# A change to a kernel

A Trainium2 kernel in raw Bass. Each change is traced through the code before it is run; then its result is given, and at the end why.

## The inputs

From the reference program:

~~~python
kernel_name = 'mk_xattn_ffn_d2_seqx_r4_8812b3'
~~~

The reference program's inputs, by name, type and shape:

~~~text
x: float32 [4, 512, 512]
ctx_1024: float32 [4, 512, 256]
L0_xattn_in_proj_w: float32 [512, 256]
L0_xattn_conv_w: float32 [512, 4]
L0_xattn_conv_b: float32 [512]
L0_xattn_x_proj_w: float32 [48, 512]
L0_xattn_dt_proj_w: float32 [512, 16]
L0_xattn_dt_proj_b: float32 [512]
L0_xattn_A_log: float32 [512, 16]
L0_xattn_D: float32 [512]
L0_ffn_router_w: float32 [512, 8]
L0_ffn_gate_w: float32 [8, 512, 512]
L0_ffn_up_w: float32 [8, 512, 512]
L0_ffn_down_w: float32 [8, 512, 512]
L0_ffn_shared_gate_w: float32 [512, 512]
L0_ffn_shared_up_w: float32 [512, 512]
L0_ffn_shared_down_w: float32 [512, 512]
L1_xattn_in_proj_w: float32 [512, 256]
L1_xattn_conv_w: float32 [512, 1, 4]
L1_xattn_conv_b: float32 [512]
L1_xattn_x_proj_w: float32 [48, 512]
L1_xattn_dt_proj_w: float32 [512, 16]
L1_xattn_dt_proj_b: float32 [512]
L1_xattn_A_log: float32 [512, 16]
L1_xattn_D: float32 [512]
L1_ffn_gate_w: float32 [8, 512]
L1_ffn_shared_gate_w: float32 [1, 512]
L1_ffn_shared_gate_up_w: float32 [2816, 512]
L1_ffn_shared_down_w: float32 [512, 1408]
L1_ffn_w13: float32 [8, 704, 512]
L1_ffn_w2: float32 [8, 512, 352]
~~~

## The kernel

This version passes the check below. Parts that the changes do not touch are left out, as marked.

~~~python
from contextlib import ExitStack
import concourse.bass as bass
from concourse import mybir
F32 = mybir.dt.float32
I32 = mybir.dt.int32
U32 = mybir.dt.uint32
ALU = mybir.AluOpType
ACT = mybir.ActivationFunctionType
AX = mybir.AxisListType.X
P = 128
B, L, D = 4, 512, 512
T = B * L // P
NJ = D // P
DC = 256 // P
NS, NR, NTAP = 16, 16, 4
E = 8
DK = D // P
FS = 1408
SUB, FSUB = 4, FS // 4
NCHUNK = FS // P
# ... lines 21 to 23 left out
        self.F = (512, 352)[k]
        self.choices = (1, 2)[k]
        self.chunks = [(f, min(P, self.F - f)) for f in range(0, self.F, P)]
# ... lines 27 to 29 left out
        self.NL = (E, E + 1)[k]
def at_least(eng, sem, n):
    if not (isinstance(n, int) and n <= 0):
        eng.wait_ge(sem, n)
def in_pairs(eng, n, body):
    body(0, 0)
    body(1, 1)
    with eng.Fori(1, n // 2 - 1) as i:
        body(i * 2, 0)
        body(i * 2 + 1, 1)
    body(n - 2, 0)
    body(n - 1, 1)
# ... lines 42 to 46 left out
class Chain:
    def __init__(self, eng, sem, per=0, turn=0, base=0):
        self.eng, self.sem, self.n, self.turn, self.per, self.base = eng, sem, 0, turn, per, base
# ... lines 50 to 55 left out
def program(nc, x, ctxT, mix, moe0, moe1, out):
    ctx = ExitStack()
    with ctx:
        def sb(name, shape, dt=F32):
            return ctx.enter_context(nc.sbuf_tensor(name, shape, dt))
        held = []
        def sem(name):
            held.append(nc.alloc_semaphore(name=name))
            return held[-1]
        def clear_semaphores():
            nc.all_engine_barrier()
            nc.clear_and_free_semaphores(held)
            nc.all_engine_barrier()
            held.clear()
        def dram(name, shape, dt=F32):
            return nc.dram_tensor(name, shape, dt, kind="Internal").ap()
        X = sb("X", [P, T, D])
        Y = sb("Y", [P, T, L])
        big = sb("big", [P, DK * 2 * FS + NCHUNK * D])
# ... lines 75 to 79 left out
        W = sb("W", [P, 12 * 512])
# ... lines 81 to 85 left out
        zb = [W[:, 512 * i:512 * (i + 1)] for i in range(2)]
        zth = [W[:, 1024 + 512 * i:1024 + 512 * (i + 1)] for i in range(2)]
        vb = [W[:, 2048 + 512 * i:2048 + 512 * (i + 1)] for i in range(4)]
        dtwT = sb("dtwT", [P, D])
        xds = sb("xds", [P, B, L])
        cw = sb("cw", [P, NJ, NTAP])
        cbias = sb("cbias", [P, NJ])
# ... lines 93 to 99 stand in the diff
        du = [wk(2), wk(3)]
        dBu = [wk(4), wk(5)]
# ... lines 102 to 108 stand in the diff
        zero = wk(0)
        slot = sb("slot", [P, 2, T], I32)
        wgt = sb("wgt", [P, 3, T])
        eid = sb("eid", [1, 40], I32)
        bank = [ctx.enter_context(nc.psum_tensor(f"bank{i}", [P, 512], F32)) for i in range(8)]
        bc_d = dram("bc_d", [2 * B, 32, L])
        sh_d = dram("sh_d", [T, P, D])
        moes = [Moe(0), Moe(1)]
# ... lines 117 to 119 left out
        def stage_setup():
            s_x, s_z, s_c, s_zero = sem("x_in"), sem("const_set"), sem("const_done"), sem("zeroed")
            with nc.Block() as block:
                @block.sync
                def _(sp):
                    sp.dma_start(X[:, :, :], x.rearrange("(t p) d -> p t d", p=P)).then_inc(s_x, 16)
                    sp.wait_ge(s_z, 2)
                    for k in range(2):
                        n = moes[k].tiles
                        sp.dma_start(xs_d[k].rearrange("(t p) d -> p t d", p=P),
                                     zero.unsqueeze(1).broadcast_to([P, n, D])).then_inc(s_zero, 16)
                    sp.wait_ge(s_x, 16)
                    sp.wait_ge(s_zero, 32)
                @block.gpsimd
                def _(pool):
                    nc.gpsimd.memset(ident[:, :], 0.0).then_inc(s_z, 1)
# ... lines 136 to 141 stand in the diff
                    pool.wait_ge(s_c, 1)
        def stage_proj(k):
            m = mix[k]
            n = f"p{k}_"
            w_in, ctx_in = sem(n + "weights_in"), sem(n + "ctx_in")
            xp_done, xpad_done, conv_done = sem(n + "xp_done"), sem(n + "xpad_done"), sem(n + "conv_done")
            th_done, u_done, xd_done, xds_done = sem(n + "th_done"), sem(n + "u_done"), sem(n + "xd_done"), sem(n + "xds_done")
            bc_out, chain, expa, pad0 = sem(n + "bc_out"), sem(n + "chain"), sem(n + "exp_a"), sem(n + "pad0")
            XP, XD = [bank[0], bank[1]], bank[2]
            with nc.Block() as block:
                @block.sync
                def _(sp):
                    sp.dma_start(winT, m["in_proj"].rearrange("(c p) e -> p c e", p=P)).then_inc(w_in, 16)
                    sp.dma_start(cx, ctxT.rearrange("b (c p) l -> p b c l", p=P)).then_inc(ctx_in, 16)
                    sp.dma_start(xprT, m["x_proj"].rearrange("(j p) r -> p j r", p=P)).then_inc(w_in, 16)
                    sp.wait_ge(pad0, 4)
                    sp.dma_start(dtwT[0:NR, :], m["dt_proj"]).then_inc(w_in, 16)
                    sp.dma_start(cw[:, :, :], m["conv_w"].rearrange("(j p) w -> p j w", p=P)).then_inc(w_in, 16)
# ... lines 160 to 168 left out
                def _(pe):
# ... lines 170 to 177 left out
                    def batch(b):
                        for j in range(NJ):
                            at_least(pe, xpad_done, b * NJ + j - 1)
                            for c in range(DC):
                                last = nc.tensor.matmul(XP[j % 2][:, :], winT[:, c, j * P:(j + 1) * P], cx[:, b, c, :],
# ... lines 183 to 189 left out
                def _(pool):
                    nc.gpsimd.memset(dtwT[:, :], 0.0).then_inc(pad0, 1)
                    nc.gpsimd.memset(xds[:, :, :], 0.0).then_inc(pad0, 1)
# ... lines 193 to 212 left out
                def _(dve):
# ... lines 214 to 222 left out
                    def batch(b):
# ... lines 224 to 228 left out
                        for j in range(NJ):
# ... lines 230 to 233 left out
                            for w in range(1, NTAP):
                                ins = nc.vector.scalar_tensor_tensor(cv[j % 2], xpad[j % 2][:, w:w + L], cw[:, j, w:w + 1],
# ... lines 236 to 238 left out
                            ins.then_inc(conv_done, 1)
# ... lines 240 to 244 left out
        def scan_stage(k, side, pair):
            n = f"s{k}_"
            B_in, C_in = [sem(n + f"B_in{c}") for c in range(4)], [sem(n + f"C_in{c}") for c in range(4)]
            dt_done, pre_read, t_done, sp_l = sem(n + "dt_done"), sem(n + "dt_read"), sem(n + "exp_done"), sem(n + "log_done")
            poly_done, delta_done, du_done = sem(n + "poly_done"), sem(n + "delta_done"), sem(n + "du_done")
            dA_done, dBu_done, scan_done, hC_done = sem(n + "dA_done"), sem(n + "dBu_done"), sem(n + "scan_done"), sem(n + "hC_done")
            sum_done, y_done, picked, tmp_done = sem(n + "sum_done"), sem(n + "y_done"), sem(n + "picked"), sem(n + "tmp_done")
            H, YS = bank[0:4], bank[4]
# ... lines 253 to 258 stand in the diff
                    if ring[(v - d) % sums] == ring[v]:
                        return d
            def nxt(b, j):
                if isinstance(b, int) and b * NJ + j == B * NJ - 1:
                    return None
                return (b, j + 1) if j < NJ - 1 else (b + 1, 0)
            def loads(sp):
                def chunk(b, c):
                    src = bc_d[b + k * B]
                    sp.dma_start(Bb[:, 4 * c:4 * c + 4, :], src[4 * c:4 * c + 4, :].partition_broadcast(P)).then_inc(B_in[c], 16)
                    sp.dma_start(Cb[:, 4 * c:4 * c + 4, :], src[NS + 4 * c:NS + 4 * c + 4, :].partition_broadcast(P)).then_inc(C_in[c], 16)
# ... lines 270 to 314 left out
            def scalar(act):
# ... lines 316 to 335 left out
                def batch(b):
                    for j in range(NJ):
                        for i in range(NS):
# ... lines 339 to 342 left out
                            nc.scalar.activation(H[i % 4][:, :], delta[j % 2], ACT.Exp,
                                                 scale=An[:, j, i:i + 1]).then_inc(dA_done, 1)
                            if y_at + 3 <= i <= y_at + 5 and nxt(b, j):
                                prep(*nxt(b, j), i - y_at - 3)
                            side.step("act", act, b, j * NS + i)
                in_batches(act, batch)
                side.after("act", act)
            def pool_du(pool, b, j):
                g = b * NJ + j
                pool.wait_ge(delta_done, g + 1)
# ... lines 353 to 358 stand in the diff
                            s = b * 64 + j * 16 + i
                            if j == 0 and i % 4 == 0:
# ... lines 361 to 366 stand in the diff
                                pool_du(pool, *nxt(b, j))
                            side.step("pool", pool, b, j * NS + i)
                in_batches(pool, batch)
                side.after("pool", pool)
            def dve_poly(dve, b, j):
                dve.wait_ge(sp_l, b * NJ + j + 1)
                nc.vector.scalar_tensor_tensor(poly, poly, 13.0 / 16.0, expo, ALU.add, ALU.mult).then_inc(poly_done, 1)
            def dve_pick(j):
                nc.vector.copy_predicated(logp, du[j % 2].bitcast(U32), poly).then_inc(picked, 1)
            def dve_delta(dve, b, j):
                dve.wait_ge(picked, b * NJ + j + 1)
                nc.vector.tensor_tensor(delta[j % 2], logp, delta[j % 2], ALU.add).then_inc(delta_done, 1)
            def dve_hC(dve, b, j, i):
# ... lines 380 to 384 left out
                if i % per == 0:
                    at_least(dve, sum_done, g * sums + v - before(v) + 1)
                    nc.vector.tensor_tensor(hC[ring[v]], H[i % 4][:, :], Cb[:, i, :], ALU.mult).then_inc(hC_done, 1)
                else:
                    at_least(dve, hC_done, s - 1)
                    nc.vector.tensor_tensor(hC[2], H[i % 4][:, :], Cb[:, i, :], ALU.mult).then_inc(tmp_done, 1)
                    dve.wait_ge(tmp_done, g * sums + v + 1)
                    dve.wait_ge(hC_done, s)
                    nc.vector.tensor_tensor(hC[ring[v]], hC[ring[v]], hC[2], ALU.add).then_inc(hC_done, 1)
            def dve_y(dve, b, j):
                g = b * NJ + j
                dve.wait_ge(sum_done, (g + 1) * sums)
                nc.vector.scalar_tensor_tensor(Y[:, g, :], Y[:, g, :], dsk[:, j:j + 1], YS[:, :],
                                               ALU.mult, ALU.add).then_inc(y_done, 1)
            def vector(dve):
                dve_poly(dve, 0, 0)
# ... lines 401 to 412 stand in the diff
                            dve.wait_ge(dBu_done, s + 1)
                            nc.vector.tensor_tensor_scan(H[i % 4][:, :], H[i % 4][:, :], dBu[i % 2], 0.0,
                                                         ALU.mult, ALU.add).then_inc(scan_done, 1)
                            if i:
                                dve_hC(dve, b, j, i - 1)
                            elif not start:
                                dve_hC(dve, *last_group, NS - 1)
                            if i == y_at and not (isinstance(b, int) and b * NJ + j == 0):
# ... lines 421 to 438 left out
        def stage_stats(name):
            chain, ve, sd, rs = sem(name + "chain"), sem(name + "var_eps"), sem(name + "sqrt"), sem(name + "rstd")
# ... lines 441 to 453 left out
                def _(act):
                    act.wait_ge(ve, 1)
                    nc.scalar.activation(rstdx[:, :, 0], rstd[:, :, 0], ACT.Sqrt).then_inc(sd, 1)
        def stage_gate(k):
            n = f"g{k}_"
            z_done, th_done, g_done, v_done = sem(n + "z_done"), sem(n + "th_done"), sem(n + "g_done"), sem(n + "v_done")
            tr_done, x_done = sem(n + "tr_done"), sem(n + "x_done")
            with nc.Block() as block:
# ... lines 462 to 482 left out
                def _(act):
                    def batch(b):
                        for j in range(NJ):
                            t = b * NJ + j
                            act.wait_ge(z_done, t + 1)
                            at_least(act, g_done, t - 1)
                            nc.scalar.activation(zth[j % 2], zb[j % 2], ACT.Tanh).then_inc(th_done, 1)
                    in_batches(act, batch)
                @block.tensor
                def _(pe):
                    def batch(b):
                        pe.wait_ge(v_done, (b + 1) * NJ)
                        for i in range(NJ):
                            t = b * NJ + i
                            at_least(pe, x_done, t - 1)
                            for j in range(NJ):
                                last = nc.tensor.transpose(bank[i % 2][:, j * P:(j + 1) * P], vb[j][:, i * P:(i + 1) * P], ident[:, :])
                            last.then_inc(tr_done, 1)
                    in_batches(pe, batch)
        xn = [wk(0), wk(1)]
        xT = [wk(2), wk(3)]
# ... lines 504 to 511 stand in the diff
            if k == 0:
                return [W[:, 2048 * i:2048 * (i + 1)].rearrange("p (c f) -> p c f", c=DK) for i in range(3)]
            R = W if q == 0 else Y[:, :, :].rearrange("p t l -> p (t l)")
            gu = R[:, 0:DK * 2 * F].rearrange("p (c f) -> p c f", c=DK)
            dn = R[:, DK * 2 * F:DK * 2 * F + 3 * D].rearrange("p (c n) -> p c n", c=3)
            return [gu[:, :, 0:F], gu[:, :, F:2 * F], dn]
        def expert_sems(n):
            names = ("xn_done xtr_done xT_done g_done u_done s_done h_done htr_done hT_done d_done yo_done "
                     "y_out lg_done lg_read chain").split()
            return {a: sem(n + a) for a in names}
        def pe_transpose_x(pe, S, t, q, xn_step=1):
            pe.wait_ge(S["xn_done"], (t + 1) * xn_step) if xn_step == 1 else pe.wait_ge(S["xn_in"][q], (t - q) * 8 + 16)
            at_least(pe, S["xT_done"], t)
            for c in range(DK):
                last = nc.tensor.transpose(TX[:, c * P:(c + 1) * P], xn[q][:, c * P:(c + 1) * P], ident[:, :])
            last.then_inc(S["xtr_done"], 1)
        def pe_logits(pe, S, t, q, NL):
            at_least(pe, S["lg_read"], t)
            for c in range(DK):
                last = nc.tensor.matmul(LGB[:, 0:NL], xT[q][:, c * P:(c + 1) * P], rw[:, c * NL:(c + 1) * NL],
                                        start=c == 0, stop=c == DK - 1)
            last.then_inc(S["lg_done"], 1)
        def act_copy_xT(act, S, t, q):
            act.wait_ge(S["xtr_done"], t + 1)
            at_least(act, S["u_done"], t - 1)
            nc.scalar.copy(xT[q], TX[:, :]).then_inc(S["xT_done"], 1)
        def act_tanh(act, S, t, q, F):
            act.wait_ge(S["g_done"], t + 1)
            at_least(act, S["htr_done"], t - 1)
            nc.scalar.activation(sg[q][:, 0:F], G_[q][:, 0:F], ACT.Tanh, scale=0.5).then_inc(S["s_done"], 1)
        def dve_h(dve, S, t, q, F):
            dve.wait_ge(S["s_done"], t + 1)
            nc.vector.scalar_tensor_tensor(sg[q][:, 0:F], sg[q][:, 0:F], 1.0, G_[q][:, 0:F], ALU.add,
                                           ALU.mult).then_inc(S["chain"], 1)
            dve.wait_ge(S["chain"], t + 1)
            dve.wait_ge(S["u_done"], t + 1)
            nc.vector.scalar_tensor_tensor(sg[q][:, 0:F], sg[q][:, 0:F], 0.5, U_[q][:, 0:F], ALU.mult,
                                           ALU.mult).then_inc(S["h_done"], 1)
        def pe_gate_up(pe, S, t, q, w, F):
            pe.wait_ge(S["xT_done"], t + 1)
            at_least(pe, S["h_done"], t - 1)
            for dst, wm, done in ((G_[q], w[0], "g_done"), (U_[q], w[1], "u_done")):
                if "w_in" in S:
                    pe.wait_ge(*S["w_in"](t, q, done))
                for c in range(DK):
                    last = nc.tensor.matmul(dst[:, 0:F], xT[q][:, c * P:(c + 1) * P], wm[:, c, :],
                                            start=c == 0, stop=c == DK - 1)
                last.then_inc(S[done], 1)
        def pe_down(pe, S, t, q, w, chunks):
            pe.wait_ge(S["h_done"], t + 1)
            at_least(pe, S["hT_done"], t)
            for c, (f0, fn) in enumerate(chunks):
                last = nc.tensor.transpose(TH[0:fn, c * P:(c + 1) * P], sg[q][:, f0:f0 + fn], ident[:, :])
# ... lines 565 to 569 left out
            for c, (f0, fn) in enumerate(chunks):
                last = nc.tensor.matmul(YD[:, :], hT[q][0:fn, c * P:(c + 1) * P], w[2][0:fn, c, :],
                                        start=c == 0, stop=c == len(chunks) - 1)
            last.then_inc(S["d_done"], 1)
        def act_copy_hT(act, S, t, q, chunks):
            act.wait_ge(S["htr_done"], t + 1)
# ... lines 576 to 578 left out
            ins = nc.scalar.copy(hT[q][:, 0:n], TH[:, 0:n])
            if len(full) < len(chunks):
                fn = chunks[-1][1]
                ins.then_inc(S["hT_part"], 1)
                ins = nc.scalar.copy(hT[q][0:fn, n:n + P], TH[0:fn, n:n + P])
                act.wait_ge(S["hT_part"], t + 1)
            ins.then_inc(S["hT_done"], 1)
        def act_copy_y(act, S, t, q):
            act.wait_ge(S["d_done"], t + 1)
            at_least(act, S["y_out"][q], (t - q) * 8)
            nc.scalar.copy(yo[q], YD[:, :]).then_inc(S["yo_done"], 1)
        def is_last(t, n):
# ... lines 591 to 661 stand in the diff
            w_in = sem("f1_weights_in")
            NL = E + 1
            yf = Y[:, :, :].rearrange("p t l -> p (t l)")
            hF = [yf[:, FS * q:FS * (q + 1)] for q in range(2)]
            hFT = [yf[:, FS * (2 + q):FS * (3 + q)] for q in range(2)]
            parts = [(0, 4), (4, 4), (8, 3)]
            with nc.Block() as block:
                @block.sync
                def _(sp):
                    sp.dma_start(rw[:, 0:DK * NL].rearrange("p (c e) -> p c e", c=DK), w["router"].rearrange("(c p) e -> p c e", p=P)).then_inc(w_in, 16)
                    sp.dma_start(sgu, w["shared_gate_up"].rearrange("(c p) f -> p c f", p=P)).then_inc(w_in, 16)
                    sp.dma_start(sdw, w["shared_down"].rearrange("(c p) n -> p c n", p=P)).then_inc(w_in, 16)
                    def body(t, q):
                        sp.wait_ge(S["yo_done"], t + 1)
                        sp.dma_start(sh_d[t], yo[q]).then_inc(S["y_out"][q], 16)
# ... lines 677 to 680 left out
                def _(dve):
                    def norm(t, q):
                        at_least(dve, S["xtr_done"], t - 1)
                        nc.vector.tensor_scalar(xn[q], X[:, t, :], mv[:, t, 0:1], rstd[:, t, 0:1],
                                                ALU.subtract, ALU.mult).then_inc(S["xn_done"], 1)
                    def body(t, q):
# ... lines 687 to 701 left out
                        nc.vector.tensor_copy(lg[:, t, 0:NL], LGB[:, 0:NL]).then_inc(S["lg_read"], 1)
# ... lines 703 to 705 left out
                    def copy_xT(t, q):
                        act.wait_ge(S["xtr_done"], t + 1)
                        at_least(act, S["lg_done"], t - 1)
                        nc.scalar.copy(xT[q], TX[:, :]).then_inc(S["xT_done"], 1)
# ... lines 710 to 772 left out
        def stage_route(k):
            M = moes[k]
# ... lines 775 to 800 left out
                def _(pool):
                    nc.gpsimd.iota(revi, pattern=[[0, T], [-1, E]], base=E, channel_multiplier=0).then_inc(io, 1)
                    nc.gpsimd.memset(ones, 1.0).then_inc(io, 1)
                    nc.gpsimd.memset(below, 1.0).then_inc(io, 1)
                    pool.wait_ge(io, 3)
                    nc.gpsimd.affine_select(out=below, in_=below, compare_op=ALU.is_gt, fill=0.0,
                                            base=0, pattern=[[1, P]], channel_multiplier=-1).then_inc(io, 1)
                    nc.gpsimd.iota(tili, pattern=[[1, NT], [0, E]], base=0, channel_multiplier=0).then_inc(io, 1)
                @block.tensor
                def _(pe):
                    pe.wait_ge(io, 5)
                    pe.wait_ge(pfx, 1)
                    nc.tensor.matmul(bank[0][:, 0:TE], below, ohs, start=True, stop=True)
                    nc.tensor.matmul(bank[1][:, 0:TE], ones, ohs, start=True, stop=True).then_inc(pfx, 1)
                @block.scalar
                def _(act):
                    act.wait_ge(ex, 1)
                    nc.scalar.activation(exb, exb, ACT.Exp).then_inc(ex, 1)
# ... lines 819 to 890 left out
            xn_done, sc_out, ex, ex2 = sem(n + "xn_done"), [sem(n + f"scattered{q}") for q in range(2)], sem(n + "exp"), sem(n + "sig")
# ... lines 892 to 895 left out
                    def body(t, q):
                        at_least(dve, sc_out[q], (t - q) * 8 * NC)
                        nc.vector.tensor_scalar(xn[q], X[:, t, :], mv[:, t, 0:1], scale[:, t, 0:1],
                                                ALU.subtract, ALU.mult).then_inc(xn_done, 1)
# ... lines 900 to 908 left out
                    def _(act):
                        nc.scalar.activation(wgt[:, 2, :], lg[:, :, E], ACT.Exp, scale=-1.0).then_inc(ex, 1)
# ... lines 911 to 921 left out
        def stage_experts(k, w):
            M = moes[k]
            N, F, chunks, NB = M.tiles, M.F, M.chunks, M.sets
            S = expert_sems(f"e{k}_")
            S["y_out"] = [sem(f"e{k}_y_out{q}") for q in range(2)]
# ... lines 927 to 938 left out
            with nc.Block() as block:
# ... lines 940 to 947 left out
                        sp.dma_start(WS[q][0], w["gate"][e].rearrange("(c p) f -> p c f", p=P)).then_inc(wsem["g"][q % NB], 16)
# ... lines 949 to 961 left out
                def _(pool):
                    def body(t, q):
                        pool.wait_ge(S["yo_done"], t + 1)
                        pool.dma_start(ys_v[t], yo[q]).then_inc(S["y_out"][q], 16)
                    in_pairs(pool, N, body)
                    for q in range(2):
                        pool.wait_ge(S["y_out"][q], 8 * N)
                @block.vector
                def _(dve):
                    in_pairs(dve, N, lambda t, q: dve_h(dve, S, t, q, F))
                @block.scalar
                def _(act):
                    def body(t, q):
# ... lines 975 to 987 left out
                def _(pe):
                    def body(t, q):
# ... lines 990 to 993 left out
                        pe_gate_up(pe, S, t, q, WS[q], F)
                        if not is_first(t):
                            pe_down(pe, S, t - 1, 1 - q, WS[1 - q], chunks)
                        if is_last(t, N):
                            pe_down(pe, S, t, q, WS[q], chunks)
                    in_pairs(pe, N, body)
        class Nothing:
            def before(self, name, eng):
# ... lines 1002 to 1009 stand in the diff
                self.per = self.N // B
                assert self.per * B == self.N and self.per % 2 == 0
                names = "xT_done xtr_done g_done s_done h1_done u_done h_done htr_done hT_done d_done yo_done y_out g_in u_in d_in"
                self.S = {a: sem(f"e{k}_" + a) for a in names.split()}
                self.x_in = [sem(f"e{k}_x_in{q}") for q in range(2)]
                self.xs = xs_d[k].rearrange("(t p) d -> t p d", p=P)
# ... lines 1016 to 1020 left out
            def step(self, name, eng, b, n):
                steps = NJ * NS
                for p in range(n * self.per * self.PIECES // steps, (n + 1) * self.per * self.PIECES // steps):
                    f = p // self.PIECES
                    {"sp": self.sync, "pe": self.tensor, "act": self.scalar, "dve": self.vector,
                     "pool": self.nothing}[name](eng, b * self.per + f, f % 2, p % self.PIECES)
            def nothing(self, eng, t, q, m):
                pass
            def before(self, name, eng):
# ... lines 1030 to 1038 left out
            def after(self, name, eng):
                for t in (self.N, self.N + 1):
                    for m in range(self.PIECES):
                        {"sp": self.sync, "pe": self.tensor, "act": self.scalar, "dve": self.vector,
                         "pool": self.nothing}[name](eng, t, t % 2, m)
                if name == "sp":
                    eng.wait_ge(self.S["y_out"], 16 * self.N)
# ... lines 1046 to 1053 left out
            def sync(self, sp, t, q, m):
                S, N = self.S, self.N
# ... lines 1056 to 1073 left out
            def tensor(self, pe, t, q, m):
                S, N = self.S, self.N
# ... lines 1076 to 1108 left out
            def copy_xT(self, act, t, q):
                act.wait_ge(self.S["xtr_done"], t + 1)
                at_least(act, self.S["u_done"], t - 1)
                nc.scalar.copy(self.xT[q], self.TB[:, :]).then_inc(self.S["xT_done"], 1)
            def scalar(self, act, t, q, m):
                S, N = self.S, self.N
# ... lines 1115 to 1128 left out
            def vector(self, dve, t, q, m):
                S, N = self.S, self.N
                if m == 9 and self.has(t, 0, N):
                    dve.wait_ge(S["s_done"], t + 1)
                    nc.vector.scalar_tensor_tensor(self.sg, self.sg, 1.0, self.G[:, :], ALU.add, ALU.mult).then_inc(S["h1_done"], 1)
# ... lines 1134 to 1136 left out
                    nc.vector.scalar_tensor_tensor(self.sg, self.sg, 0.5, self.U[:, :], ALU.mult, ALU.mult).then_inc(S["h_done"], 1)
        def stage_combine(k):
# ... lines 1139 to 1142 left out
            x_done, ch, o_out = sem(n + "x_done"), sem(n + "chain"), sem(n + "out")
            buf = [[W[:, 512 * (3 * q + i):512 * (3 * q + i + 1)] for i in range(3)] for q in range(2)]
            o_v = out.rearrange("(t p) d -> t p d", p=P)
            with nc.Block() as block:
# ... lines 1147 to 1159 left out
                def _(pool):
                    for t in range(T):
                        at_least(pool, x_done, t - 1)
                        for c in range(NC):
                            nc.gpsimd.indirect_dma_start(
                                out=buf[t % 2][1 + c], out_offset=None, in_=ys_d[k][:, :],
                                in_offset=bass.IndirectOffsetOnAxis(ap=slot[:, c, t:t + 1].bitcast(U32), axis=0)).then_inc(ga_in[t % 2], 16)
                @block.vector
                def _(dve):
                    link = Chain(dve, ch)
                    for t in range(T):
# ... lines 1171 to 1173 left out
                        if k == 0:
                            link(nc.vector.tensor_tensor(xt, xt, buf[q][0], ALU.add))
                            dve.wait_ge(ga_in[q], (t // 2 + 1) * 16)
                            nc.vector.tensor_tensor(xt, xt, buf[q][1], ALU.add).then_inc(x_done, 1)
                        else:
                            link(nc.vector.scalar_tensor_tensor(xt, buf[q][0], wgt[:, 2, t:t + 1], xt, ALU.mult, ALU.add))
                            dve.wait_ge(ga_in[q], (t // 2 + 1) * 32)
                            link(nc.vector.scalar_tensor_tensor(xt, buf[q][1], wgt[:, 0, t:t + 1], xt, ALU.mult, ALU.add))
# ... lines 1182 to 1192 stand in the diff
        stage_proj(1)
        scan_stage(1, Experts(0, moe0), pair=True)
        clear_semaphores()
        stage_combine(0)
        stage_stats("m1_")
        stage_gate(1)
        stage_stats("n1_")
        stage_shared1(moe1)
        clear_semaphores()
# ... lines 1202 to 1205 left out
        clear_semaphores()
def kernel(**inputs):
# ... lines 1208 to 1235 left out
    moe0 = {
# ... lines 1237 to 1242 left out
    F = w13.shape[2] // 2
# ... lines 1244 to 1254 left out
~~~

## The check

Each version is built for the chip and then run in the instruction-level simulator with its race detector on. The run must end, and the outputs must be finite and agree with the reference within bounds. A version can fail by a data race, a semaphore race, a deadlock, NaN or inf, wrong values, a read of memory that it has not written, or a refusal by the build. The simulator fills memory that was never written with NaN and refuses most reads of bytes that still belong to an earlier tile.

## Change 1, to the kernel above

~~~diff
--- before.py
+++ after.py
@@ -93,7 +93,7 @@
         dtb = sb("dtb", [P, NJ])
         dsk = sb("dsk", [P, NJ])
         An = sb("An", [P, NJ, NS])
-        work = sb("work", [P, 19 * 512])
+        work = sb("work", [P, 20 * 512])
         def wk(i):
             return work[:, 512 * i:512 * (i + 1)]
         delta = [wk(0), wk(1)]
@@ -102,7 +102,10 @@
         hC = [wk(6 + i) for i in range(3)]
         expo, logp, poly = wk(9), wk(10), wk(11)
         mv = sb("mv", [P, T, 2])
-        bst = wk(0)[:, 0:12].rearrange("p (q s) -> p q s", q=2)
+        bst = sb("bst", [P, 2, 6])
+        mvr = sb("mvr", [P, NJ, 2])
+        ve = sb("ve", [P, NJ])
+        powers = sb("powers", [P, 2])
         rstd = sb("rstd", [P, T, 1])
         rstdx = sb("rstdx", [P, T, 1])
         ident = sb("ident", [P, P])
@@ -136,6 +139,8 @@
                     nc.gpsimd.memset(zero, 0.0).then_inc(s_z, 1)
                     nc.gpsimd.memset(pbias[:, 0:1], -0.75 * 3.0 ** -0.5)
                     nc.gpsimd.memset(pbias[:, 1:2], 2.0 ** -7)
+                    nc.gpsimd.memset(powers[:, 0:1], 1e-5)
+                    nc.gpsimd.memset(powers[:, 1:2], -0.5)
                     pool.wait_ge(s_z, 2)
                     nc.gpsimd.affine_select(out=ident[:, :], in_=ident[:, :], compare_op=ALU.not_equal, fill=1.0,
                                             base=0, pattern=[[-1, P]], channel_multiplier=1).then_inc(s_c, 1)
@@ -253,6 +258,7 @@
             per = 2 if pair else 1
             sums = NS // per
             y_at = 2 if pair else 1
+            side.y_done = y_done
             ring = [i % 2 for i in range(sums)] if pair else [i % 3 for i in range(NS - 1)] + [1]
             def before(v):
                 for d in range(1, sums + 1):
@@ -353,6 +359,7 @@
                 nc.gpsimd.tensor_tensor(du[j % 2], delta[j % 2], Y[:, g, :], ALU.mult).then_inc(du_done, 1)
             def gpsimd(pool):
                 pool_du(pool, 0, 0)
+                side.before("pool", pool)
                 def batch(b):
                     for j in range(NJ):
                         for i in range(NS):
@@ -361,6 +368,7 @@
                                 pool.wait_ge(B_in[i // 4], (b + 1) * 16)
                             if i == 0:
                                 pool.wait_ge(du_done, b * NJ + j + 1)
+                            side.ahead("pool", pool, b, j * NS + i)
                             at_least(pool, scan_done, s - 1)
                             nc.gpsimd.tensor_tensor(dBu[i % 2], du[j % 2], Bb[:, i, :], ALU.mult).then_inc(dBu_done, 1)
                             if nxt(b, j) and i == 14:
@@ -401,12 +409,14 @@
                 dve.wait_ge(poly_done, 1)
                 dve_pick(0)
                 dve_delta(dve, 0, 0)
+                side.before("dve", dve)
                 def batch(b):
                     for j in range(NJ):
                         for i in range(NS):
                             s = b * 64 + j * 16 + i
                             start = isinstance(b, int) and s == 0
                             last_group = (b, j - 1) if j else (b - 1, NJ - 1)
+                            side.ahead("dve", dve, b, j * NS + i)
                             if i == 11 and nxt(b, j):
                                 dve.wait_ge(poly_done, b * NJ + j + 2)
                             dve.wait_ge(dA_done, s + 1)
@@ -504,8 +514,8 @@
         sg = [wk(4), wk(5)]
         hT = [wk(6), wk(7)]
         yo = [wk(8), xds[:, 0, :]]
-        lg = xds[:, 1, 0:T * (E + 1)].rearrange("p (t e) -> p t e", t=T)
-        rw = xds[:, 1, T * (E + 1):(T + DK) * (E + 1)]
+        lg = sb("lg", [P, T, E + 1])
+        rw = sb("rw", [P, DK * (E + 1)])
         G_, U_, TX, TH, YD, LGB = [bank[0], bank[2]], [bank[1], bank[3]], bank[4], bank[5], bank[6], bank[7]
         def wset(k, q):
             F = moes[k].F
@@ -591,71 +601,6 @@
             return isinstance(t, int) and t == n - 1
         def is_first(t):
             return isinstance(t, int) and t == 0
-        def stage_shared0(w):
-            S = expert_sems("f0_")
-            S["y_out"] = [sem(f"f0_y_out{q}") for q in range(2)]
-            w_in = sem("f0_weights_in")
-            W0 = wset(0, 0)
-            F, chunks, NL = 512, moes[0].chunks, E
-            with nc.Block() as block:
-                @block.sync
-                def _(sp):
-                    sp.dma_start(rw[:, 0:DK * NL].rearrange("p (c e) -> p c e", c=DK), w["router"].rearrange("(c p) e -> p c e", p=P)).then_inc(w_in, 16)
-                    for i, name in enumerate(("shared_gate", "shared_up", "shared_down")):
-                        sp.dma_start(W0[i], w[name].rearrange("(c p) f -> p c f", p=P)).then_inc(w_in, 16)
-                    def body(t, q):
-                        sp.wait_ge(S["yo_done"], t + 1)
-                        sp.dma_start(sh_d[t], yo[q]).then_inc(S["y_out"][q], 16)
-                    in_pairs(sp, T, body)
-                    for q in range(2):
-                        sp.wait_ge(S["y_out"][q], 8 * T)
-                @block.vector
-                def _(dve):
-                    def norm(t, q):
-                        at_least(dve, S["xtr_done"], t - 1)
-                        nc.vector.tensor_scalar(xn[q], X[:, t, :], mv[:, t, 0:1], rstd[:, t, 0:1],
-                                                ALU.subtract, ALU.mult).then_inc(S["xn_done"], 1)
-                    def body(t, q):
-                        if is_first(t):
-                            norm(0, 0)
-                            norm(1, 1)
-                        if not (isinstance(t, int) and t >= T - 2):
-                            norm(t + 2, q)
-                        dve.wait_ge(S["lg_done"], t + 1)
-                        nc.vector.tensor_copy(lg[:, t, 0:NL], LGB[:, 0:NL]).then_inc(S["lg_read"], 1)
-                        dve_h(dve, S, t, q, F)
-                    in_pairs(dve, T, body)
-                @block.scalar
-                def _(act):
-                    def body(t, q):
-                        if is_first(t):
-                            act_copy_xT(act, S, 0, 0)
-                        if not is_last(t, T):
-                            act_copy_xT(act, S, t + 1, 1 - q)
-                        act_tanh(act, S, t, q, F)
-                        if not is_first(t):
-                            act_copy_hT(act, S, t - 1, 1 - q, chunks)
-                            act_copy_y(act, S, t - 1, 1 - q)
-                        if is_last(t, T):
-                            act_copy_hT(act, S, t, q, chunks)
-                            act_copy_y(act, S, t, q)
-                    in_pairs(act, T, body)
-                @block.tensor
-                def _(pe):
-                    pe.wait_ge(w_in, 64)
-                    def body(t, q):
-                        if is_first(t):
-                            pe_transpose_x(pe, S, 0, 0)
-                        if not is_last(t, T):
-                            pe_transpose_x(pe, S, t + 1, 1 - q)
-                        pe.wait_ge(S["xT_done"], t + 1)
-                        pe_logits(pe, S, t, q, NL)
-                        pe_gate_up(pe, S, t, q, W0, F)
-                        if not is_first(t):
-                            pe_down(pe, S, t - 1, 1 - q, W0, chunks)
-                        if is_last(t, T):
-                            pe_down(pe, S, t, q, W0, chunks)
-                    in_pairs(pe, T, body)
         def stage_shared1(w):
             S = expert_sems("f1_")
             S["y_out"] = [sem(f"f1_y_out{q}") for q in range(2)]
@@ -1002,8 +947,244 @@
                 pass
             def step(self, name, eng, b, n):
                 pass
-            after = before
-        class Experts:
+            ahead, after = step, before
+        class Shared(Nothing):
+            START, FRAME, PIECES = 15, 14, 64
+            ADD, ROUND = (8, 9, 11, 12), (7, 8, 10, 11)
+            def __init__(self, w):
+                self.w = w
+                made_by = {"dve": "z_done zg_done v_done x_done st_done mv_done xn_done h1_done h_done lg_read",
+                           "act": "zt_done xT_done s_done hT_done yo_done",
+                           "pe": "vtr_done xtr_done g_done u_done lg_done htr_done d_done",
+                           "pool": "ve_done rstd_done", "sp": "y_out"}
+                self.made_by = {e: v.split() for e, v in made_by.items()}
+                self.S = {a: sem("sh_" + a) for v in self.made_by.values() for a in v}
+                self.w_in = sem("sh_weights_in")
+                self.W0 = wset(0, 0)
+                self.G, self.U, self.TB = bank[5], bank[6], bank[7]
+                self.xn, self.xT, self.sg, self.hT = wk(12), [wk(13), wk(14)], wk(15), wk(16)
+                self.zth, self.yo = self.xn, self.sg
+                self.v = [wk(17), wk(18), wk(19), big[:, 2 * NS * L:2 * NS * L + 512]]
+            def past(self, eng, name, n):
+                eng.wait_ge(self.S[name], n + 1)
+            def before(self, name, eng):
+                for a in self.made_by[name]:
+                    eng.sem_inc(self.S[a], 1)
+                if name == "sp":
+                    eng.dma_start(rw[:, 0:DK * E].rearrange("p (c e) -> p c e", c=DK),
+                                  self.w["router"].rearrange("(c p) e -> p c e", p=P)).then_inc(self.w_in, 16)
+                    for i, m in enumerate(("shared_gate", "shared_up", "shared_down")):
+                        eng.dma_start(self.W0[i], self.w[m].rearrange("(c p) f -> p c f", p=P)).then_inc(self.w_in, 16)
+            def pieces(self, n):
+                span = NJ * NS - self.START
+                k = n - self.START
+                return [divmod(p, self.FRAME) for p in range(k * self.PIECES // span, (k + 1) * self.PIECES // span)] if k >= 0 else []
+            def step(self, name, eng, b, n):
+                last = isinstance(b, int) and b == B
+                if not last or n < NS:
+                    self.gate(name, eng, b, *divmod(n, NS))
+                if isinstance(b, int) and b == 0:
+                    return
+                t0 = b * NJ - NJ
+                run = {"sp": self.sync, "pe": self.tensor, "act": self.scalar, "dve": self.vector, "pool": self.gpsimd}[name]
+                run(eng, b, t0, n, [])
+                run(eng, b, t0, None, self.pieces(n))
+            def ahead(self, name, eng, b, n):
+                if isinstance(b, int) and b == 0:
+                    return
+                t0 = b * NJ - NJ
+                at = self.pieces(n)
+                if name == "dve":
+                    if n == self.ADD[0] + 1:
+                        self.past(eng, "x_done", t0 + 1)
+                    if n == self.ADD[0] + 2:
+                        self.past(eng, "st_done", t0 + 1)
+                    for r, m in at:
+                        if m == 2 and r < NJ - 1:
+                            self.past(eng, "st_done", t0 + r + 2)
+                        if m == 1 and r:
+                            self.past(eng, "lg_done", t0 + r)
+                if name == "pool":
+                    if n == self.ADD[0] + 4:
+                        self.past(eng, "ve_done", t0 + 1)
+                    for r, m in at:
+                        if m == 4 and r < NJ - 1:
+                            self.past(eng, "ve_done", t0 + r + 2)
+            def after(self, name, eng):
+                for n in range(NJ * NS):
+                    self.ahead(name, eng, B, n)
+                    self.step(name, eng, B, n)
+                if name == "sp":
+                    self.past(eng, "y_out", 16 * T)
+            def gate(self, name, eng, b, j, i):
+                first = isinstance(b, int) and b == 0
+                if first and j == 0:
+                    return
+                g, v = b * NJ + (j - 1), self.v[(j - 1) % NJ]
+                i -= 3 if j else 0
+                if name == "dve" and i == 2:
+                    self.past(eng, "vtr_done", b * NJ if j else b * NJ - NJ)
+                    nc.vector.tensor_scalar(v, X[:, g, :], mv[:, g, 0:1], rstdx[:, g, 0:1],
+                                            ALU.subtract, ALU.mult).then_inc(self.S["z_done"], 1)
+                if name == "act" and i == 5:
+                    self.past(eng, "z_done", g + 1)
+                    self.past(eng, "zg_done", g)
+                    if not first:
+                        self.past(eng, "xtr_done", b * NJ - NJ + (j + 1 if j else 0))
+                    nc.scalar.activation(self.zth, v, ACT.Tanh).then_inc(self.S["zt_done"], 1)
+                if name == "dve" and i == 5:
+                    self.past(eng, "zt_done", g + 1)
+                    nc.vector.scalar_tensor_tensor(v, self.zth, 1.0, v, ALU.add, ALU.mult).then_inc(self.S["zg_done"], 1)
+                if name == "dve" and i == 6:
+                    eng.wait_ge(self.y_done, g + 1)
+                    self.past(eng, "zg_done", g + 1)
+                    nc.vector.tensor_tensor(v, v, Y[:, g, :], ALU.mult).then_inc(self.S["v_done"], 1)
+            def bn(self, r, X_t):
+                nc.vector.bn_stats(bst[:, r % 2, :], X_t).then_inc(self.S["st_done"], 1)
+            def vector(self, dve, b, t0, n, at):
+                S, past = self.S, self.past
+                banks = [self.G, self.U, self.TB, self.G]
+                for r in range(NJ):
+                    if n == self.ADD[r]:
+                        past(dve, "vtr_done", t0 + r + 1)
+                        nc.vector.tensor_tensor(X[:, t0 + r, :], X[:, t0 + r, :], banks[r][:, :], ALU.add).then_inc(S["x_done"], 1)
+                if n == self.ADD[0] + 1:
+                    self.bn(0, X[:, t0, :])
+                if n == self.ADD[0] + 2:
+                    nc.vector.bn_aggr(mvr[:, 0, :], bst[:, 0, :]).then_inc(S["mv_done"], 1)
+                if n == self.ADD[0] + 5:
+                    self.norm(dve, b, t0, 0)
+                for r, m in at:
+                    if r < NJ - 1:
+                        if m == 0:
+                            self.bn(r + 1, X[:, t0 + (r + 1), :])
+                        if m == 2:
+                            nc.vector.bn_aggr(mvr[:, r + 1, :], bst[:, (r + 1) % 2, :]).then_inc(S["mv_done"], 1)
+                        if m == 5:
+                            self.norm(dve, b, t0, r + 1)
+                    if r < NJ:
+                        if m == 9:
+                            past(dve, "s_done", t0 + r + 1)
+                            nc.vector.scalar_tensor_tensor(self.sg, self.sg, 1.0, self.G[:, :], ALU.add, ALU.mult).then_inc(S["h1_done"], 1)
+                        if m == 11:
+                            past(dve, "h1_done", t0 + r + 1)
+                            past(dve, "u_done", t0 + r + 1)
+                            nc.vector.scalar_tensor_tensor(self.sg, self.sg, 0.5, self.U[:, :], ALU.mult, ALU.mult).then_inc(S["h_done"], 1)
+                    if m == 1 and r:
+                        nc.vector.tensor_copy(lg[:, t0 + (r - 1), 0:E], self.G[:, 0:E]).then_inc(S["lg_read"], 1)
+            def norm(self, dve, b, t0, r):
+                self.past(dve, "rstd_done", t0 + r + 1)
+                self.past(dve, "xtr_done", t0 + r)
+                self.past(dve, "zg_done", b * NJ + max(r - 1, 0))
+                nc.vector.tensor_scalar(self.xn, X[:, t0 + r, :], mvr[:, r, 0:1], rstd[:, t0 + r, 0:1],
+                                        ALU.subtract, ALU.mult).then_inc(self.S["xn_done"], 1)
+            def gpsimd(self, pool, b, t0, n, at):
+                def root(r, second):
+                    if not second:
+                        self.past(pool, "mv_done", t0 + r + 1)
+                        nc.gpsimd.tensor_tensor(ve[:, r:r + 1], mvr[:, r, 1:2], powers[:, 0:1], ALU.add).then_inc(self.S["ve_done"], 1)
+                    else:
+                        nc.gpsimd.tensor_copy(mv[:, t0 + r, 0:1], mvr[:, r, 0:1])
+                        nc.gpsimd.tensor_tensor(rstd[:, t0 + r, 0:1], ve[:, r:r + 1], powers[:, 1:2], ALU.pow).then_inc(self.S["rstd_done"], 1)
+                if n in (self.ADD[0] + 3, self.ADD[0] + 4):
+                    root(0, n == self.ADD[0] + 4)
+                for r, m in at:
+                    if r < NJ - 1 and m in (2, 4):
+                        root(r + 1, m == 4)
+            def transpose(self, dst, src, done):
+                for c in range(DK):
+                    last = nc.tensor.transpose(dst[:, c * P:(c + 1) * P], src[:, c * P:(c + 1) * P], ident[:, :])
+                last.then_inc(self.S[done], 1)
+            def product(self, dst, at, w, c, done):
+                ins = nc.tensor.matmul(dst[:, :], at[:, c * P:(c + 1) * P], w[:, c, :], start=c == 0, stop=c == DK - 1)
+                if c == DK - 1:
+                    ins.then_inc(self.S[done], 1)
+            def tensor(self, pe, b, t0, n, at):
+                S, past = self.S, self.past
+                for r, (dst, free, count) in enumerate(((self.G, "lg_read", 0), (self.U, "hT_done", 0),
+                                                        (self.TB, "yo_done", 0), (self.G, "x_done", 1))):
+                    if n == self.ROUND[r]:
+                        if r == 0:
+                            past(pe, "v_done", b * NJ)
+                        past(pe, free, t0 + count)
+                        for j in range(NJ):
+                            last = nc.tensor.transpose(dst[:, j * P:(j + 1) * P], self.v[j][:, r * P:(r + 1) * P], ident[:, :])
+                        last.then_inc(S["vtr_done"], 1)
+                if n == self.START - 1:
+                    past(pe, "xn_done", t0 + 1)
+                    past(pe, "x_done", t0 + NJ)
+                    self.transpose(self.TB, self.xn, "xtr_done")
+                for r, m in at:
+                    if m == 0 and r:
+                        past(pe, "h_done", t0 + r)
+                        self.transpose(self.U, self.sg, "htr_done")
+                    if r < NJ:
+                        if m == 1:
+                            pe.wait_ge(self.w_in, 64)
+                            past(pe, "xT_done", t0 + r + 1)
+                        if m == 1 and r:
+                            past(pe, "lg_read", t0 + r)
+                        if 1 <= m <= 4:
+                            self.product(self.G, self.xT[r % 2], self.W0[0], m - 1, "g_done")
+                        if m == 6 and r:
+                            past(pe, "hT_done", t0 + r)
+                        if 6 <= m <= 9:
+                            self.product(self.U, self.xT[r % 2], self.W0[1], m - 6, "u_done")
+                        if m == 11:
+                            past(pe, "h1_done", t0 + r + 1)
+                            for c in range(DK):
+                                last = nc.tensor.matmul(self.G[:, 0:E], self.xT[r % 2][:, c * P:(c + 1) * P],
+                                                        rw[:, c * E:(c + 1) * E], start=c == 0, stop=c == DK - 1)
+                            last.then_inc(S["lg_done"], 1)
+                    if m == 6 and r < NJ - 1:
+                        past(pe, "xn_done", t0 + r + 2)
+                        if r > 1:
+                            past(pe, "yo_done", t0 + r - 1)
+                        self.transpose(self.TB, self.xn, "xtr_done")
+                    d0 = 10 if r < NJ else 4
+                    if d0 <= m < d0 + DK and r:
+                        if m == d0:
+                            past(pe, "hT_done", t0 + r)
+                            past(pe, "xT_done", t0 + min(r + 2, NJ))
+                            past(pe, "yo_done", t0 + r - 1)
+                        self.product(self.TB, self.hT, self.W0[2], m - d0, "d_done")
+            def scalar(self, act, b, t0, n, at):
+                S, past = self.S, self.past
+                def copy_xT(r):
+                    past(act, "xtr_done", t0 + r + 1)
+                    past(act, "lg_done", t0 + max(r - 1, 0))
+                    nc.scalar.copy(self.xT[r % 2], self.TB[:, :]).then_inc(S["xT_done"], 1)
+                def copy_y(r):
+                    past(act, "d_done", t0 + r + 1)
+                    past(act, "htr_done", t0 + min(r + 2, NJ))
+                    nc.scalar.copy(self.yo, self.TB[:, :]).then_inc(S["yo_done"], 1)
+                if n == self.START + 1:
+                    copy_xT(0)
+                for r, m in at:
+                    if m == 3 and 2 <= r < NJ:
+                        copy_y(r - 2)
+                    if (m == 5 if r < NJ else m == 2) and r:
+                        past(act, "htr_done", t0 + r)
+                        past(act, "d_done", t0 + r - 1)
+                        nc.scalar.copy(self.hT, self.U[:, :]).then_inc(S["hT_done"], 1)
+                    if m == 8 and r < NJ:
+                        past(act, "g_done", t0 + r + 1)
+                        past(act, "htr_done", t0 + r)
+                        act.wait_ge(S["y_out"], (t0 + max(r - 1, 0)) * 16 + 1)
+                        nc.scalar.activation(self.sg, self.G[:, :], ACT.Tanh, scale=0.5).then_inc(S["s_done"], 1)
+                    if m == 10 and r < NJ - 1:
+                        copy_xT(r + 1)
+                    if r == NJ and m == 1:
+                        copy_y(NJ - 2)
+                    if r == NJ and m == 7:
+                        act.wait_ge(S["y_out"], (t0 + NJ - 1) * 16 + 1)
+                        copy_y(NJ - 1)
+            def sync(self, sp, b, t0, n, at):
+                for r, m in at:
+                    for tile in ([r - 2] if m == 5 and 2 <= r else []) + ([NJ - 1] if r == NJ and m == 7 else []):
+                        self.past(sp, "yo_done", t0 + tile + 1)
+                        sp.dma_start(sh_d[t0 + tile], self.yo).then_inc(self.S["y_out"], 16)
+        class Experts(Nothing):
             PIECES = 14
             def __init__(self, k, w):
                 self.k, self.w, self.N = k, w, moes[k].tiles
@@ -1182,11 +1363,10 @@
                             nc.vector.scalar_tensor_tensor(xt, buf[q][2], wgt[:, 1, t:t + 1], xt, ALU.mult, ALU.add).then_inc(x_done, 1)
         stage_setup()
         stage_proj(0)
-        scan_stage(0, Nothing(), pair=False)
         stage_stats("m0_")
-        stage_gate(0)
-        stage_stats("n0_")
-        stage_shared0(moe0)
+        clear_semaphores()
+        scan_stage(0, Shared(moe0), pair=False)
+        clear_semaphores()
         stage_route(0)
         stage_scatter(0)
         clear_semaphores()
~~~

### Trace

1. The hunks, in order.
 - `work` grows from 19 to 20 slices of 512 floats.
 - `bst` gets its own tensor; `mvr`, `ve` and `powers` are new.
 - The setup adds two Pool memsets of `powers`.
 - `scan_stage` sets `side.y_done` and adds `side.before` and `side.ahead` on Pool and DVE.
 - `lg` and `rw` leave `xds` for their own tensors.
 - `stage_shared0` is deleted.
 - `Nothing.ahead` is added, and `Shared` is a new class: banks 5 to 7, `wk(12)` to `wk(19)`, the tail of `big`, 21 `sh_` semaphores and `sh_weights_in`. `Experts` now derives from `Nothing`.
 - The driver runs `stage_stats("m0_")`, then the scan with `Shared(moe0)`. The calls `stage_gate(0)`, `stage_stats("n0_")` and `stage_shared0` go.

2. Space. X 32768, Y 32768, `big` 16896 floats = 67584, W 24576, dtwT 2048, xds 8192 and `work` 40960 total 208896 bytes per partition. The printed small tensors add: cw 64, cbias, dtb and dsk 48, An 256, mv 128, bst 48, mvr 32, ve 16, powers 8, rstd and rstdx 128, ident 512, slot 128, wgt 192, eid 160, lg 576, rw 144. That is 2440, so 211336. The Trainium skill's SBUF page gives about 208 KiB usable, 212992. About 1.6 KiB is left; `pbias` and any other allocation in the left-out lines are not sized. No overflow is shown.

3. Does the fourth `v` collide? `big[:, 2 * NS * L:2 * NS * L + 512]` is floats 16384 to 16895, past two 16×512 blocks for `Bb` and `Cb`, and it ends exactly at the size of `big`.

4. `powers`: do readers see it written? The memsets are issued on Pool in setup and the only reads are Pool tensor_tensor in `root`, blocks later. They are ahead of `pool.wait_ge(s_c, 1)` and the block ends. The operands are in SBUF, legal for GpSimd.

5. Semaphore bias. `before` does `eng.sem_inc(self.S[a], 1)` for each name, and `past(name, n)` waits for n + 1. So `past(name, n)` means n real increments. The DVE and Pool calls of `before` are added by the diff; those of the other engines lie in left-out lines.

6. Frames. START 15, FRAME 14, PIECES 64, span 49. Pieces p = 14r + m run over r = 0..3 fully and r = 4 with m = 0..7. Step n = 15 + k runs p from 64k//49 to 64(k+1)//49. So p = 5 (norm of tile 1) falls at n = 19, p = 6 (its transpose) at n = 20, p = 19 (norm of tile 2) at n = 30, p = 33 (norm of tile 3) at n = 41.

7. Gate with ordinary b. For j > 0 the tanh and `zg_done` come at i = 8, so n = 24, 40, 56; for j = 0 they come at n = 5 for group b*4 − 1. `v_done` follows, and PE's first round at n = 7 waits for b*4 of them. `y_done` for that group is issued at i = `y_at` = 1. The order fits.

8. PSUM. Round 0 writes G after `lg_read` t0, U after `hT_done` t0, TB after `yo_done` t0, and round 3 writes G after `x_done` t0 + 1, the add that read round 0. Transposing `xn` into TB at n = 14 waits for all four adds. The scan's printed banks are 0 to 4, so 5 to 7 are separate.

9. `yo` is `sg`. `copy_y(r)` waits `htr_done` t0 + min(r+2, 4), so the transposes that read `sg` are over; the tanh of frame r waits `y_out` for t0 + r − 1 tiles. Only one store is in flight on `y_out`: each later `yo` write follows a wait on the full count. This also avoids the shared-semaphore trouble of the Trainium skill's DMA page.

10. `xn` and `zth` share `wk(12)`. Does something order norm against the gate in both directions? In a middle batch b = 2, t0 = 4, tanh at j = 1 (n = 24) waits `xtr_done` 4 + 2, i.e. tiles 0 and 1 of the batch; tile 1 is transposed at n = 20. The other way, `norm` has `self.past(dve, "zg_done", b * NJ + max(r - 1, 0))`: r = 0 and r = 1 ask 8, r = 2 asks 9, r = 3 asks 10. Group 8 is gated at n = 24 before n = 30; group 9 at n = 40 before n = 41. Both are met.

11. Is the same wait met in the extra pass? `after` runs `self.step(name, eng, B, n)` with b = B = 4, t0 = 12. `step` has `last = isinstance(b, int) and b == B` and `if not last or n < NS:`, so the gate is called only for n < 16, which means j = 0, group 15.

12. Counting `zg_done`: b = 0 gives j = 1, 2, 3, three groups; b = 1, 2, 3 give four each, twelve; b = 4 gives one. That is 16 real increments and 1 from `before`: 17 in all. The name is incremented by no other line of `Shared`.

13. In that pass, norm(0) and norm(1) ask `past(zg_done, 16)`, a wait for 17, which is met. norm(2), at n = 30 through `m == 5`, r = 1, asks `past(zg_done, 4 * 4 + 1)`, a wait for 18. No further gate exists; the group 16 it names would belong to batch 4. The `max` bounds r from below and nothing bounds the count for b = B.

14. DVE is the engine both waiting and the sole producer of `zg_done`, so it stops there. `xn_done` for tile 14 never comes, PE stops at `past(pe, "xn_done", t0 + r + 2)` with r = 1, and Activation and SP then lack `xT_done` and `yo_done`. The block cannot end. The printed text holds every line of `norm`, `gate`, `step` and `after` of `Shared`, so no unseen line supplies the eighteenth increment.

15. Other places. `mvr[:, r]` is reread by norm before its next-batch rewrite on DVE, and `rstd_done` orders Pool's reads. The DVE adds take one PSUM input each. The Pool `pow` is a form whose legality the Trainium skill does not say. None of these shows a certain fault.

16. Weighing. The wait for 18 against a supply of 17 holds on every schedule and is reached in the drain pass after the scan, with nothing found certain before it. The expected end is a hang of DVE inside the first scan's tail.

Verdict before the run: it deadlocks (chance of passing: 4 in 100).

### Result

The version deadlocked.

~~~text
DeadlockException: Deadlock detected!
simulate(): machine quiescent with 30 timeline(s) still parked — deadlock:
  core 0 I-1846: parked on SemWait { wait: SyncWait { sync_type: semaphore, id: 106, ant_name: Some("sh_xn_done"), wait_mode: sem_ge_imm, wait_value: Some(16), wait_reg: None }, receive_overhead_ns: 29 }
  core 0 I-2833: parked on SemWait { wait: SyncWait { sync_type: semaphore, id: 116, ant_name: Some("sh_xtr_done"), wait_mode: sem_ge_imm, wait_value: Some(16), wait_reg: None }, receive_overhead_ns: 4 }
  core 0 I-3583: parked on SemWait { wait: SyncWait { sync_type: semaphore, id: 105, ant_name: Some("sh_mv_done"), wait_mode: sem_ge_imm, wait_value: Some(17), wait_reg: None }, receive_overhead_ns: 35 }
[cut]
~~~

## Trying a fix

Steps 11 to 14 found it. `sh_xn_done` 16 is PE awaiting tile 14, `sh_xtr_done` 16 Activation's `copy_xT(2)`, and `sh_mv_done` 17 Pool's `root(3)`; the rest is cut. In batch B, `norm` must ask only for the existing 16 gated groups.

~~~diff
--- before.py
+++ after.py
@@ -1076,5 +1076,5 @@
                 self.past(dve, "rstd_done", t0 + r + 1)
                 self.past(dve, "xtr_done", t0 + r)
-                self.past(dve, "zg_done", b * NJ + max(r - 1, 0))
+                self.past(dve, "zg_done", b * NJ + (0 if isinstance(b, int) and b == B else max(r - 1, 0)))
                 nc.vector.tensor_scalar(self.xn, X[:, t0 + r, :], mvr[:, r, 0:1], rstd[:, t0 + r, 0:1],
                                         ALU.subtract, ALU.mult).then_inc(self.S["xn_done"], 1)
~~~

In the last pass all four `norm` calls now wait for 17, the whole supply of `zg_done`. No later tanh writes `xn` there, so the last gate's read of `zth` stays ordered before each `norm`. Ordinary batches keep their waits. The other printed counts of the tail, up to `y_out` at 16 * T, balance. A race or hang further on, which this deadlock hid, is the remaining risk. Chance of passing: 88 in 100.

The patched version passed the check.

The pass confirms that the surplus `zg_done` wait was the only fault that this check meets (the patched version was not run on a chip). The patch cures it, and nothing of the change is given up: ordinary batches keep their waits, and in the drain pass no later tanh writes `zth`, so the extra count ordered nothing. The printed code shows no other place that needs the same mend.

## Why change 1 failed

The deciding rule comes from the code: a wait must not exceed the increments supplied. Before the change, the norm shared no buffer with the gate's tanh: `stage_gate(0)` wrote `zth` in `W` in an earlier stage, and `stage_shared0` had no drain pass. A chip would hang too (not run), since the Trainium skill's page on hangs lists unsatisfiable semaphore waits as a cause.

The trace in hindsight. The forecast before the first run was right, by the right cause. Steps 11 to 13 decided it, and they hold.

Step 1 is false: "21 `sh_` semaphores"; the lists hold 10 + 5 + 7 + 2 + 1 = 25, besides `sh_weights_in`. Step 9 is false for r = 0: "for t0 + r − 1 tiles"; `max(r - 1, 0)` makes it t0. Step 14 is false in "Activation and SP then lack `xT_done` and `yo_done`": Activation produces both, and lacks `xtr_done`; SP does lack `yo_done`.

Steps 2 and 5 rested partly on left-out lines. The build reached simulation and the patched version passed, which settles the space total, the other engines' `before` calls and step 15's Pool `pow` for this check.

To carry over. When a loop gets a drain pass in which one producer is skipped, count that producer's total increments and compare them with every wait value the pass can form from its loop index.
